# A change to a kernel

A Trainium2 kernel in Tile for eight cores. Each change is traced through the code before it is run; then its result is given, and at the end why.

## The inputs

From the reference program:

~~~python
kernel_name = 'mk_decoder_postln_d1_seqx_r4_af434f'
~~~

The reference program's inputs, by name, type and shape, before any split over the cores:

~~~text
x: bfloat16 [8, 256, 512]
ctx_512: bfloat16 [8, 256, 128]
L0_attn_w_in: bfloat16 [2048, 512]
L0_attn_w_out: bfloat16 [512, 1024]
L0_attn_conv_w: bfloat16 [1024, 1, 4]
L0_attn_conv_b: bfloat16 [1024]
L0_attn_D: bfloat16 [1024]
L0_xattn_Wq: bfloat16 [512, 512]
L0_xattn_Wkv_expand: bfloat16 [1024, 128]
L0_xattn_Wout: bfloat16 [512, 512]
L0_ffn_W_router: bfloat16 [512, 8]
L0_ffn_We_gate: bfloat16 [8, 512, 352]
L0_ffn_We_up: bfloat16 [8, 512, 352]
L0_ffn_We_down: bfloat16 [8, 352, 512]
L0_ffn_Ws_gate: bfloat16 [512, 704]
L0_ffn_Ws_up: bfloat16 [512, 704]
L0_ffn_Ws_down: bfloat16 [704, 512]
~~~

## The kernel

This version passes the check below. Parts that the changes do not touch are left out, as marked.

~~~python
import concourse.bass as bass
import concourse.tile as tile
from concourse import mybir
from concourse.masks import make_identity
from concourse.libnrt import PhysicalAddress
from concourse.replica_groups import get_dma_mask_from_physical, logical_to_physical_core_id
BF = mybir.dt.bfloat16
F32 = mybir.dt.float32
ACT = mybir.ActivationFunctionType
ALU = mybir.AluOpType
AX = mybir.AxisListType
NEG = -1.0e30
EVERY = 16.5
CAP = 64
LIMIT = 0x42800000
def input_shard_spec():
    b = ("core_a", "core_b", "hbm")
    h, ab = "hbm", ("core_a", "core_b")
    return {"x": (b, None, None), "ctx_512": (b, None, None), "L0_attn_w_out": (None, b), "L0_attn_D": (b,),
            "L0_xattn_Wq": (h, ab), "L0_xattn_Wout": (h, ab), "L0_xattn_Wkv_expand": (b, None)}
def is_ap(x):
    return hasattr(x, "tensor") and hasattr(x, "free_size")
class Lane:
    def __init__(self, board, engine, kind):
        self.board, self.engine, self.kind, self.free = board, engine, kind, 0.0
    def __getattr__(self, name):
        f = getattr(self.engine, name)
        if name in ("dma_start", "remote_dma"):
            return f
        def call(*a, **k):
            aps = [x for x in list(a) + list(k.values()) if is_ap(x)]
            out = k["out"] if "out" in k else aps[0]
            self.board.note(self, name, out, [x for x in aps if x is not out], k)
            return f(*a, **k)
        return call
    def cost(self, name, out, ins, k):
        n = max(x.free_size() for x in [out] + ins)
        psum = any("PSUM" in str(x.space) for x in [out] + ins)
        half = all("bfloat16" in str(x.dtype) for x in [out] + ins)
        scal = sum(1 for x in ins if x.free_size() == 1 and n > 1)
        if self.kind == "act":
            return n / 1200.0 + (0.051 if psum else 0.093) + 0.093 * scal
        if self.kind == "pool":
            return 0.505 if k.get("op") == ALU.pow else n / 500.0 + 0.08 if name == "tensor_tensor" else n / 980.0 + 0.05
        fast = half and name in ("tensor_copy", "tensor_tensor", "tensor_scalar") and not (psum and name == "tensor_tensor")
        return n / (1920.0 if fast else 960.0) + 0.065 + 0.05 * scal
class Board:
    def __init__(self, pe):
        self.pe, self.now, self.keys, self.posted, self.ready, self.last, self.aside = pe, 0.0, {}, [], {}, 0.0, False
        self.slots, self.read, self.gate = [], {}, {}
    def note(self, lane, name, out, ins, k):
        start = max([lane.free] + [self.ready.get(x.tensor.name, 0.0) for x in ins])
        lane.free = start + lane.cost(name, out, ins, k)
        self.ready[out.tensor.name] = lane.free + 0.13
        for x in ins:
            self.read[x.tensor.name] = lane.free + 0.13
        if not self.aside:
            self.last = max(self.last, lane.free + 0.13)
    def slot(self, tile):
        name = tile.tensor.name
        if len(self.slots) == 8:
            old = min(self.slots, key=lambda n: self.read.get(n, 1e9))
            self.slots.remove(old)
            self.gate[name] = self.read.get(old, 0.0)
        self.slots.append(name)
    def step(self, o, ins, cost):
        self.now = max([self.now, self.gate.get(o.tensor.name, 0.0)] + [self.ready.get(x.tensor.name, 0.0) for x in ins]) + cost
        self.ready[o.tensor.name] = self.now + 0.13
    def matmul(self, o, lhsT, rhs, **kw):
        share = 4 if lhsT.shape[0] == 32 else 2 if o.shape[0] == 64 else 1
        self.step(o, [lhsT, rhs], max(o.free_size() * 0.000513 / share, 0.0265))
        self.pe.matmul(o, lhsT, rhs, **kw)
    def transpose(self, o, i, ident):
        self.step(o, [i], max(o.free_size() * 0.000513, 0.0265))
        self.pe.transpose(o, i, ident)
    def post(self, key):
        self.posted.append(key)
    def run(self, *chains):
        live = [[0.0, None, c] for c in chains]
        while live:
            best = None
            for c in live:
                if c[1] is not None:
                    if c[1] not in self.keys:
                        continue
                    c[0], c[1] = max(c[0], self.keys[c[1]]), None
                if best is None or max(c[0], self.now) < max(best[0], self.now):
                    best = c
            assert best is not None, [c[1] for c in live]
            self.now = self.last = max(self.now, best[0])
            try:
                y = next(best[2])
            except StopIteration:
                live.remove(best)
                y = None
            done = max(self.last, self.now)
            for key in self.posted:
                self.keys[key] = done
            self.posted = []
            if isinstance(y, tuple):
                if y[0] == "on":
                    best[1] = y[1]
                else:
                    best[0] = max(best[0], y[1])
            else:
                best[0] = done if y is None else self.now + y
def kernel(tc, ins, outs):
    nc = tc.nc
    out = outs[0]
    D = nc.sync
    T = Board(nc.tensor)
    V, S, G = Lane(T, nc.vector, "dve"), Lane(T, nc.scalar, "act"), Lane(T, nc.gpsimd, "pool")
    E = mybir.EngineType
    with tc.sbuf_pool(name="w", bufs=1) as wp, tc.sbuf_pool(name="a", bufs=1) as ap_, \
            tc.sbuf_pool(name="r", bufs=4) as rp, tc.psum_pool(name="ps", bufs=8) as pp, \
            tc.manual_schedule(engines={E.PE, E.Activation, E.DVE, E.SP, E.Pool}):
        def ps(shape, dtype=F32):
            t = pp.tile(shape, dtype, name="ps", tag="ps")
            T.slot(t[:])
            return t
        def evac(o, i):
            a, v = (e.free + e.cost("tensor_copy", o, [i], {}) for e in (S, V))
            if a < v:
                S.copy(o, i)
            else:
                V.tensor_copy(o, i)
        ident = wp.tile([128, 128], BF, name="ident")
        make_identity(nc, ident[:])
        x_sb = ap_.tile([128, 2, 512], BF, name="x_sb")
        D.dma_start(out=x_sb[:], in_=ins["x"][0].rearrange("(t p) c -> p t c", p=128))
        win_n = wp.tile([128, 16, 512], BF, name="win_n", tag="A")
        win_src = ins["L0_attn_w_in"].rearrange("(k p) c -> p k c", p=128)
        def load_win(q, i):
            q.dma_start(out=win_n[:, 2 * i:2 * i + 2, :], in_=win_src[:, 2 * i:2 * i + 2, :])
# ... lines 135 to 137 left out
        wo_s = wp.tile([128, 4, 128], BF, name="wo_s")
        D.dma_start(out=wo_s[:], in_=ins["L0_attn_w_out"].rearrange("(k p) d -> p k d", p=128))
        wq_s = wp.tile([128, 2, 128], BF, name="wq_s")
        S.dma_start(out=wq_s[:], in_=ins["L0_xattn_Wq"].rearrange("(k p) d -> p k d", p=128))
        wx_s = wp.tile([128, 2, 128], BF, name="wx_s")
        D.dma_start(out=wx_s[:], in_=ins["L0_xattn_Wout"].rearrange("(k p) d -> p k d", p=128))
        wkv_s = wp.tile([128, 128], BF, name="wkv_s")
        S.dma_start(out=wkv_s[:], in_=ins["L0_xattn_Wkv_expand"][:, :])
        for i in (5, 2, 3, 6, 7):
            load_win(D, i)
        dd = wp.tile([128, 1], BF, name="dd")
        G.dma_start(out=dd[:], in_=ins["L0_attn_D"].rearrange("(p k) -> p k", k=1), allow_slow_non_contiguous=True)
        cwr = wp.tile([8, 4 * 128], BF, name="cwr")
        G.dma_start(out=cwr[:], in_=ins["L0_attn_conv_w"].rearrange("(k p) o j -> k (p o j)", p=128))
        cbr = wp.tile([8, 128], BF, name="cbr")
        G.dma_start(out=cbr[:], in_=ins["L0_attn_conv_b"].rearrange("(k p) -> k p", p=128))
        ctx_sb = ap_.tile([128, 2, 128], BF, name="ctx_sb")
        D.dma_start(out=ctx_sb[:], in_=ins["ctx_512"][0].rearrange("(t p) c -> p t c", p=128))
        mine = wp.tile([128, 1152], BF, name="mine", tag="Q1")
        wr = wp.tile([128, 4, 8], BF, name="wr")
        D.dma_start(out=wr[:], in_=ins["L0_ffn_W_router"].rearrange("(k p) e -> p k e", p=128))
        turn = wp.tile([1, 8], BF, name="turn")
        def heavy_loads():
            D.dma_start(out=turn[:], in_=mine[0:1, 0:8])
            for o, i in heavy:
                D.dma_start(out=o, in_=i)
        heavy = []
        wsg = wp.tile([128, 4, 704], BF, name="wsg")
        heavy.append((wsg[:], ins["L0_ffn_Ws_gate"].rearrange("(k p) h -> p k h", p=128)))
        wsu = wp.tile([128, 4, 704], BF, name="wsu")
        heavy.append((wsu[:], ins["L0_ffn_Ws_up"].rearrange("(k p) h -> p k h", p=128)))
        wsd = wp.tile([128, 6, 512], BF, name="wsd")
# ... lines 170 to 172 left out
        weg = wp.tile([128, 4, 2816], BF, name="weg")
        weu = wp.tile([128, 4, 2816], BF, name="weu")
        wed = wp.tile([128, 8, 3, 512], BF, name="wed", tag="A")
# ... lines 176 to 184 left out
        mask = wp.tile([128, 4, 128], BF, name="mask")
        G.memset(mask[:], 0.0)
        G.affine_select(out=mask[:], in_=mask[:], compare_op=ALU.is_ge, fill=NEG, base=0, pattern=[[0, 4], [-1, 128]], channel_multiplier=1)
        tri = wp.tile([128, 128], BF, name="tri")
        G.memset(tri[:], 1.0)
        G.affine_select(out=tri[:], in_=tri[:], compare_op=ALU.is_ge, fill=0.0, base=0, pattern=[[1, 128]], channel_multiplier=-1)
        iota_f = wp.tile([128, CAP], F32, name="iota_f")
        G.iota(iota_f[:], pattern=[[1, CAP]], base=1, channel_multiplier=0, allow_small_or_imprecise_dtypes=True)
        iota = wp.tile([128, CAP], BF, name="iota")
        mhalf = wp.tile([128, 1], F32, name="mhalf")
        V.memset(mhalf[:], -0.5)
        every = wp.tile([128, 8, 1152], BF, name="every", tag="EV")
        xT = wp.tile([128, 4, 256], BF, name="xT", tag="XT")
# ... lines 198 to 219 left out
        cw = wp.tile([128, 4, 8], F32, name="cw")
        selb = wp.tile([8, 8, 128], BF, name="selb", tag="Q2")
        sel4 = wp.tile([128, 4, 128], BF, name="sel4")
        def taps():
            p = ps([128, 4, 8], BF)
            for j in range(4):
                T.transpose(p[:, j, :], cwr[:].rearrange("k (p j) -> k p j", j=4)[:, :, j], ident[0:8, 0:8])
            V.tensor_copy(cw[:], p[:])
            V.tensor_copy(selb[:], ident[0:8, 0:8].unsqueeze(2).broadcast_to([8, 8, 128]))
            G.tensor_copy(iota[:], iota_f[:])
            G.tensor_copy(sel4[:, :, :], ident[:, 0:4].unsqueeze(2).broadcast_to([128, 4, 128]))
            for r in range(1, 4):
                G.tensor_copy(sel4[32 * r:32 * r + 32, :, :], ident[32 * r:32 * r + 32, 32 * r:32 * r + 4].unsqueeze(2).broadcast_to([32, 4, 128]))
        diag = wp.tile([128, 8, 4, 128], BF, name="diag", tag="DG")
        def mkdiag(dt):
            for k in range(4):
                if k == 2:
                    S.activation(diag[:, dt, k, :], ident[:], ACT.Copy, scale=cw[:, k, dt:dt + 1])
                else:
                    (V if k < 2 else G).tensor_scalar(diag[:, dt, k, :], ident[:], cw[:, k, dt:dt + 1], None, op0=ALU.mult)
        winT = wp.tile([128, 4, 2048], BF, name="winT", tag="B")
        xi = [wp.tile([128, 8, 132], BF, name="xi%d" % t, tag="XI%d" % t) for t in range(2)]
        V.memset(xi[0][:, :, 0:4], 0.0)
        hT = [ap_.tile([128, 8, 128], BF, name="hT%d" % t) for t in range(2)]
        def win_T(i):
            p = ps([128, 4, 256], BF)
            for j in range(2):
                for c in range(4):
                    T.transpose(p[:, c, 128 * j:128 * j + 128], win_n[:, 2 * i + j, 128 * c:128 * c + 128], ident[:])
            evac(winT[:, :, 256 * i:256 * i + 256], p[:])
        def silu(z):
            w = rp.tile([128, 512], BF, name="w", tag="w", bufs=4)
            S.activation(w[:], z, ACT.Silu)
            return w
# ... lines 254 to 266 left out
        def mixer(t):
            ts_ = slice(128 * t, 128 * t + 128)
            sg = []
            for g in (0, 2, 1, 3):
                yield ("on", ("win", 2 * g))
                p = ps([128, 4, 128])
                for j in range(4):
                    if j == 2:
                        yield ("on", ("win", 2 * g + 1))
                    o = 512 * g + 128 * j
                    for c in range(4):
                        T.matmul(p[:, j, :], winT[:, c, o:o + 128], xT[:, c, ts_], start=(c == 0), stop=(c == 3))
                if g < 2:
                    if t == 1 and g == 0:
                        G.tensor_copy(xi[1][:, :, 0:4], xi[0][:, :, 128:132])
                    evac(xi[t][:, 4 * g:4 * g + 4, 4:132], p[:])
                    T.post(("xi", t, g))
                else:
                    sg.append(silu(p[:].rearrange("p a b -> p (a b)")))
            if t == 1:
                for i in range(4):
                    V.memset(wed[0:32, 2 * i:2 * i + 2, 2, :], 0.0)
            for g in range(2):
                yield ("on", ("xi", t, g))
                p = ps([128, 4, 128])
                T.matmul(p[:], cbr[:], selb[:, 4 * g:4 * g + 4, :], start=True, stop=False, skip_group_check=True)
                for j in range(4):
                    for k in range(4):
                        T.matmul(p[:, j, :], diag[:, 4 * g + j, k, :], xi[t][:, 4 * g + j, 1 + k:129 + k], start=False, stop=(k == 3), skip_group_check=True)
                sc = silu(p[:].rearrange("p a b -> p (a b)"))
                V.tensor_tensor(hT[t][:, 4 * g:4 * g + 4, :].rearrange("p a b -> p (a b)"), sc[:], sg[g][:], op=ALU.mult)
                T.post(("hT", t, g))
            yield 0.0
            yield ("on", ("hT", t, 0))
            yield ("at", EVERY)
            p = ps([128, 512])
            T.matmul(p[:], ident[:], x_sb[:, t, :], start=True, stop=False)
            for k in range(8):
                if k == 4:
                    yield ("on", ("hT", t, 1))
                T.matmul(p[:], hT[t][:, k, :], every[:, k, 0:512], start=False, stop=(k == 7))
            layernorm_split(p[:], x1h[:, t, :], x1l[:, t, :])
            if t == 1:
                warm = rp.tile([128, 1], F32, name="warm", bufs=1)
                S.activation(warm[:], mhalf[:], ACT.Exp)
            yield
        ctxT = ap_.tile([128, 256], BF, name="ctxT")
        kT = ap_.tile([128, 4, 256], BF, name="kT")
        va = ap_.tile([128, 2, 16, 33], BF, name="va")
        def ctx_kv():
            yield ("at", 7.5)
            p = ps([128, 2, 128], BF)
            for t in range(2):
                T.transpose(p[:, t, :], ctx_sb[:, t, :], ident[:])
            evac(ctxT[:], p[:].rearrange("p a b -> p (a b)"))
            yield ("at", EVERY)
            for i in range(2):
                p = ps([128, 2, 256])
                for j in range(2):
                    T.matmul(p[:, j, :], every[:, 2 * i + j, 1024:1152], ctxT[:], start=True, stop=True)
                evac(kT[:, 2 * i:2 * i + 2, :], p[:])
            V.memset(va[:, :, :, 32:33], 1.0)
            for t in range(2):
                p = ps([128, 16, 32])
                T.matmul(p[:].rearrange("p a b -> p (a b)"), ctxT[:, 128 * t:128 * t + 128], every[:, 4:8, 1024:1152], start=True, stop=True)
                evac(va[:, t, :, 0:32], p[:])
            T.post("kv")
        def ln_stats(v):
            st = rp.tile([128, 6], F32, name="st")
            V.bn_stats(st[:], v)
            mv = rp.tile([128, 2], F32, name="mv")
            V.bn_aggr(mv[:], st[:])
            rs = rp.tile([128, 1], F32, name="rs")
            V.tensor_scalar(rs[:], mv[:, 1:2], 1e-5, None, op0=ALU.add)
            G.tensor_tensor(rs[:], rs[:], mhalf[:], op=ALU.pow)
            return mv, rs
        def layernorm_split(v, hi, lo):
            mv, rs = ln_stats(v)
            V.tensor_scalar(hi, v, mv[:, 0:1], rs[:], op0=ALU.subtract, op1=ALU.mult)
            T.aside = True
            nb = rp.tile([128, 1], F32, name="nb")
            V.scalar_tensor_tensor(nb[:], mv[:, 0:1], -1.0, rs[:], op0=ALU.mult, op1=ALU.mult)
            y32 = rp.tile([128, 512], F32, name="y32", bufs=2)
            S.activation(y32[:], v, ACT.Identity, bias=nb[:], scale=rs[:])
            G.tensor_tensor(lo, y32[:], hi, op=ALU.subtract)
            T.aside = False
        def transpose_act(dst, src):
            p = ps([128, 4, 128], BF)
            for c in range(4):
                T.transpose(p[:, c, :], src[:, 128 * c:128 * c + 128], ident[:])
            evac(dst, p[:])
        x1h = ap_.tile([128, 2, 512], BF, name="x1h")
        x1l = ap_.tile([128, 2, 512], BF, name="x1l")
        x1T = ap_.tile([128, 2, 4, 128], BF, name="x1T")
        x2h = ap_.tile([128, 2, 512], BF, name="x2h")
        x2l = ap_.tile([128, 2, 512], BF, name="x2l")
        x2T = ap_.tile([128, 2, 4, 128], BF, name="x2T")
        x2lT = wp.tile([128, 2, 4, 128], BF, name="x2lT", tag="XT")
        pTb = wp.tile([128, 2, 16, 128], BF, name="pTb", tag="DG")
        pTa = wp.tile([128, 16, 128], BF, name="pTa", tag="C")
        isd = 1.0 / (32.0 ** 0.5)
        def attention(t):
# ... lines 369 to 372 left out
            qT = rp.tile([128, 4, 128], BF, name="qT", bufs=2)
# ... lines 374 to 378 left out
            yield
            yield ("on", "kv")
            nm = rp.tile([128, 4, 32], BF, name="nm", bufs=2)
            V.memset(nm[:], 0.0)
            for t0 in range(0, 4, tp):
                banks = [ps([128, tp, nk]) for r in range(4)]
                for r in range(4):
                    T.matmul(banks[r][:, :, nk - 128:nk], ident[:], mask[:, 0:tp, :], start=True, stop=False, skip_group_check=True)
                for j in range(tp):
                    for r in range(4):
                        rr = slice(32 * r, 32 * r + 32)
                        T.matmul(banks[r][:, j, :], qT[rr, t0 + j, :], kT[rr, t0 + j, 0:nk], start=False, stop=(j == tp - 1), skip_group_check=True)
                for r in range(4):
                    V.tensor_reduce(nm[:, r, t0:t0 + tp], banks[r][:], axis=AX.X, op=ALU.max, negate=True)
                yield None if t0 + tp == 4 else 0.0
            p = ps([128, 128], BF)
            T.transpose(p[:], nm[:].rearrange("p a b -> p (a b)"), ident[:])
            nmT = rp.tile([128, 128], BF, name="nmT", bufs=2)
            evac(nmT[:], p[:])
            pT = [pTa[:]] if t == 0 else [pTb[:, 0], pTb[:, 1]]
            for kt in range(t + 1):
                yield None if kt == 0 else 0.0
                ks = slice(128 * kt, 128 * kt + 128)
                banks = [ps([128, 4, 128]) for r in range(4)]
                for j in range(4):
                    for r in range(4):
                        rr = slice(32 * r, 32 * r + 32)
                        T.matmul(banks[r][:, j, :], kT[rr, j, ks], qT[rr, j, :], start=(j == 0), stop=False, skip_group_check=True)
                for j in range(4):
                    for r in range(4):
                        rr = slice(32 * r, 32 * r + 32)
                        T.matmul(banks[r][:, j, :], sel4[rr, j, :], nmT[rr, :], start=False, stop=(j == 3), skip_group_check=True)
                for r in range(4):
                    pr = pT[kt][:, 4 * r:4 * r + 4, :]
                    S.activation(pr, banks[r][:], ACT.Exp, scale=isd)
                    if kt == t:
                        G.affine_select(out=pr, in_=pr, compare_op=ALU.is_ge, fill=0.0, base=0, pattern=[[0, 4], [1, 128]], channel_multiplier=-1)
            yield
            po = [ps([128, 8, 33]), ps([128, 8, 33])]
            for h in [4 * j + r for i in range(2) for r in range(4) for j in (2 * i, 2 * i + 1)]:
                r, j = h % 4, h // 4
                for kt in range(t + 1):
                    T.matmul(po[h // 8][:, h % 8, :], pT[kt][:, 4 * r + j, :], va[:, kt, h, :], start=(kt == 0 and h in (0, 8)), stop=(kt == t), skip_group_check=True)
            o_n = rp.tile([128, 16, 32], BF, name="o_n", bufs=2)
            rc = rp.tile([128, 16], F32, name="rc")
            for i, q in enumerate(po):
                V.reciprocal(rc[:, 8 * i:8 * i + 8], q[:, :, 32])
                V.tensor_tensor(o_n[:, 8 * i:8 * i + 8, :], q[:, :, 0:32], rc[:, 8 * i:8 * i + 8].unsqueeze(2).broadcast_to([128, 8, 32]), op=ALU.mult)
            yield
            oT = rp.tile([128, 4, 128], BF, name="oT", bufs=2)
            transpose_act(oT[:], o_n[:].rearrange("p a b -> p (a b)"))
            yield
            p = ps([128, 512])
            T.matmul(p[:], ident[:], x1h[:, t, :], start=True, stop=False)
            T.matmul(p[:], ident[:], x1l[:, t, :], start=False, stop=False)
            for c in range(4):
                T.matmul(p[:], oT[:, c, :], every[:, 2 * c:2 * c + 2, 768:1024], start=False, stop=(c == 3))
            layernorm_split(p[:], x2h[:, t, :], x2l[:, t, :])
            yield
            transpose_act(x2T[:, t], x2h[:, t, :])
            T.post(("x2T", t))
            yield
            yield ("at", T.ready[x2l[:].tensor.name])
            transpose_act(x2lT[:, t], x2l[:, t, :])
            yield
        most = rp.tile([1, 1], F32, name="most", bufs=1)
        def router(t, st):
            p = ps([128, 8])
            for c in range(4):
                T.matmul(p[:], x2T[:, t, c, :], wr[:, c, :], start=(c == 0), stop=False)
            for c in range(4):
                T.matmul(p[:], x2lT[:, t, c, :], wr[:, c, :], start=False, stop=(c == 3))
            lg = rp.tile([128, 8], F32, name="lg")
            V.tensor_copy(lg[:], p[:])
            m8 = rp.tile([128, 8], F32, name="m8")
            V.max(m8[:], lg[:])
            mk = rp.tile([128, 8], BF, name="mk%d" % t, bufs=1)
            V.tensor_scalar(mk[:], lg[:], m8[:, 1:2], None, op0=ALU.is_ge)
            T.aside = True
            ex = rp.tile([128, 8], F32, name="ex")
            V.tensor_scalar(ex[:], lg[:], m8[:, 0:1], None, op0=ALU.subtract)
            sm = rp.tile([128, 1], F32, name="sm")
# ... lines 461 to 465 left out
            pos = rp.tile([128, 8], BF, name="pos%d" % t, bufs=1)
            V.tensor_tensor(pos[:], p[:], mk[:], op=ALU.mult)
            P = rp.tile([128, 8, CAP], BF, name="P", bufs=2)
# ... lines 469 to 471 left out
            cmb = rp.tile([128, 8], BF, name="cmb%d" % t, bufs=1)
            V.scalar_tensor_tensor(cmb[:], ex[:], sm[:], mk[:], op0=ALU.mult, op1=ALU.mult)
            Pc = rp.tile([128, 8, CAP], BF, name="Pc", bufs=2)
            G.tensor_tensor(Pc[:], P[:], cmb[:].unsqueeze(2).broadcast_to([128, 8, CAP]), op=ALU.mult)
            T.aside = False
            st["P"], st["Pc"], st["mk"], st["pos"], st["cmb"] = P, Pc, mk, pos, cmb
            T.post(("P", t))
            yield 0.0
            if t == 1:
                p = ps([1, 16])
                T.matmul(p[:, 0:8], tri[:, 127:128], s0["mk"][:], start=True, stop=False, skip_group_check=True)
                T.matmul(p[:, 8:16], tri[:, 127:128], mk[:], start=False, stop=True, skip_group_check=True)
                T.aside = True
                V.tensor_reduce(most[:], p[:], axis=AX.X, op=ALU.max)
                T.aside = False
                T.post("most")
            yield
        def second_pass(acc):
            v, a, g, pe = nc.vector, nc.scalar, nc.gpsimd, nc.tensor
            scr = wp.tile([128, 8, 1152], BF, name="scr", tag="EV")
            flat = scr[:].rearrange("p a b -> p (a b)")
            def part(o, n):
                return flat[:, o:o + n]
            def bank(shape, dtype=F32):
                return pp.tile(shape, dtype, name="ps", tag="ps")
            f3 = "p a b c -> p (a b c)"
            for t, st in enumerate((s0, s1)):
                P = part(0, 8 * CAP).rearrange("p (e s) -> p e s", s=CAP)
                Pc = part(8 * CAP, 8 * CAP).rearrange("p (e s) -> p e s", s=CAP)
                PcT = part(16 * CAP, 512).rearrange("p (i q) -> p i q", q=128)
                Xg = part(1536, 2048).rearrange("p (c s) -> p c s", c=4)
                hr = part(3584, 1536).rearrange("p (e k s) -> p e k s", e=8, k=3)
                Y = part(5120, 2048).rearrange("p (i c) -> p i c", c=512)
                late = rp.tile([128, 8], BF, name="late")
                v.tensor_scalar(late[:], st["pos"][:], float(-CAP), None, op0=ALU.add)
                v.tensor_tensor(P, iota[:].unsqueeze(1).broadcast_to([128, 8, CAP]), late[:].unsqueeze(2).broadcast_to([128, 8, CAP]), op=ALU.is_equal)
                g.tensor_tensor(Pc, P, st["cmb"][:].unsqueeze(2).broadcast_to([128, 8, CAP]), op=ALU.mult)
                for c in range(4):
                    p = bank([128, 8 * CAP])
                    pe.matmul(p[:], x2h[:, t, 128 * c:128 * c + 128], P.rearrange("p e s -> p (e s)"), start=True, stop=True)
                    v.tensor_copy(Xg[:, c, :], p[:])
                p = bank([128, 4, 128], BF)
                for c in range(4):
                    pe.transpose(p[:, c, :], Pc.rearrange("p e s -> p (e s)")[:, 128 * c:128 * c + 128], ident[:])
                v.tensor_copy(PcT, p[:])
                for i in range(4):
                    pg, pu = bank([128, 2, 3, CAP]), bank([128, 2, 3, CAP])
                    for w, p in ((weg, pg), (weu, pu)):
                        for j in range(2):
                            e = 2 * i + j
                            for k in range(3):
                                o = 352 * e + min(128 * k, 224)
                                for c in range(4):
                                    pe.matmul(p[:, j, k, :], w[:, c, o:o + 128], Xg[:, c, CAP * e:CAP * e + CAP], start=(c == 0), stop=(c == 3))
                    th = rp.tile([128, 384], F32, name="th", tag="th", bufs=2)
                    a.activation(th[:], pg[:].rearrange(f3), ACT.Tanh, scale=0.5)
                    w = rp.tile([128, 384], BF, name="w", tag="w", bufs=4)
                    v.scalar_tensor_tensor(w[:], th[:], 1.0, pg[:].rearrange(f3), op0=ALU.add, op1=ALU.mult)
                    v.scalar_tensor_tensor(hr[:, 2 * i:2 * i + 2].rearrange(f3), w[:], 0.5, pu[:].rearrange(f3), op0=ALU.mult, op1=ALU.mult)
                for i in range(4):
                    p = bank([128, 512])
                    for k in range(3):
                        for j in range(2):
                            pe.matmul(p[64 * j:64 * j + 64, :], hr[:, 2 * i + j, k, :], wed[:, 2 * i + j, k, :], start=(k == 0), stop=(k == 2), skip_group_check=True)
                    a.copy(Y[:, i, :], p[:])
                for i in range(4):
                    pe.matmul(acc[t][:], PcT[:, i, :], Y[:, i, :], start=False, stop=False, skip_group_check=True)
        def silu_mul(dst, pg, pu, n):
            th = rp.tile([128, n], F32, name="th", tag="th", bufs=2)
            S.activation(th[:], pg, ACT.Tanh, scale=0.5)
            w = rp.tile([128, n], BF, name="w", tag="w", bufs=4)
            V.scalar_tensor_tensor(w[:], th[:], 1.0, pg, op0=ALU.add, op1=ALU.mult)
            V.scalar_tensor_tensor(dst, w[:], 0.5, pu, op0=ALU.mult, op1=ALU.mult)
        def shared(t, st):
            yield ("on", ("x2T", t))
            hs = hs_all[:, t]
            st["hs"] = hs
            for g in range(2):
                pg, pu = ps([128, 3, 128]), ps([128, 3, 128])
                for w, p in ((wsg, pg), (wsu, pu)):
                    for j in range(3):
                        o = min(128 * (3 * g + j), 576)
                        for c in range(4):
                            T.matmul(p[:, j, :], w[:, c, o:o + 128], x2T[:, t, c, :], start=(c == 0), stop=(c == 3))
                    yield 0.0
                silu_mul(hs[:, 3 * g:3 * g + 3, :].rearrange("p a b -> p (a b)"), pg[:].rearrange("p a b -> p (a b)"), pu[:].rearrange("p a b -> p (a b)"), 384)
            T.post(("hs", t))
        def experts(t, st):
            P, Pc = st["P"], st["Pc"]
            Xg = wp.tile([128, 4, 8 * CAP], BF, name="Xg", tag="SG")
            for c in range(4):
                p = ps([128, 8 * CAP])
                T.matmul(p[:], x2h[:, t, 128 * c:128 * c + 128], P[:].rearrange("p e s -> p (e s)"), start=True, stop=True)
                evac(Xg[:, c, :], p[:])
            T.post(("Xg", t))
            yield 0.0
            PcT = rp.tile([128, 4, 128], BF, name="PcT", bufs=1)
            transpose_act(PcT[:], Pc[:].rearrange("p e s -> p (e s)"))
            yield ("on", ("Xg", t))
            hr = wp.tile([128, 8, 3, CAP], BF, name="hr", tag="Q1")
            for i in range(4):
                pg, pu = ps([128, 2, 3, CAP]), ps([128, 2, 3, CAP])
                for w, p in ((weg, pg), (weu, pu)):
                    for j in range(2):
                        e = 2 * i + j
                        yield ("at", 21.5 + 2.3 * e)
                        for k in range(3):
                            o = 352 * e + min(128 * k, 224)
                            for c in range(4):
                                T.matmul(p[:, j, k, :], w[:, c, o:o + 128], Xg[:, c, CAP * e:CAP * e + CAP], start=(c == 0), stop=(c == 3))
                f = "p a b c -> p (a b c)"
                silu_mul(hr[:, 2 * i:2 * i + 2].rearrange(f), pg[:].rearrange(f), pu[:].rearrange(f), 384)
                T.post(("hr", t, i))
                yield 0.0
            Y = wp.tile([128, 4, 512], BF, name="Y", tag="XI0")
            for i in range(4):
                yield ("on", ("hr", t, i))
                yield ("at", 42.5 if i < 2 else 46.5)
                p = ps([128, 512])
                for k in range(3):
                    for j in range(2):
                        T.matmul(p[64 * j:64 * j + 64, :], hr[:, 2 * i + j, k, :], wed[:, 2 * i + j, k, :], start=(k == 0), stop=(k == 2), skip_group_check=True)
                evac(Y[:, i, :], p[:])
                T.post(("Y", t))
            yield 0.0
            yield ("on", ("hs", t))
            hs = st["hs"]
            if t == 0:
                yield ("on", "most")
                tc.mark_branch_hint_location("late", 0, engines=[E.PE, E.Activation, E.DVE, E.Pool])
                for q, s in enumerate((s0, s1)):
                    s["acc"] = ps([128, 512])
                    T.matmul(s["acc"][:], ident[:], x2h[:, q, :], start=True, stop=False, skip_group_check=True)
            p = st["acc"]
            for k in range(6):
                T.matmul(p[:], hs[:, k, :], wsd[:, k, :], start=False, stop=False, skip_group_check=True)
            T.post(("acc", t))
            if t == 0:
                n = nc.values_load(most[:].bitcast(mybir.dt.int32), engines=[E.PE, E.Activation, E.DVE, E.Pool], min_val=0, max_val=0x43000000,
                                   skip_runtime_bounds_check_because="a count of at most 128 tokens as float32 bits")
                with tc.If(n > LIMIT, preferred_fallthrough_block=True, label="late"):
                    second_pass([s0["acc"], s1["acc"]])
            yield 0.0
            yield ("on", ("Y", t))
            for i in range(4):
                T.matmul(p[:], PcT[:, i, :], Y[:, i, :], start=False, stop=(i == 3), skip_group_check=True)
            mv, rs = ln_stats(p[:])
            y = ap_.tile([128, 512], BF, name="y%d" % t)
            V.tensor_scalar(y[:], p[:], mv[:, 0:1], rs[:], op0=ALU.subtract, op1=ALU.mult)
            st["y"] = y
            yield
        def gather_all(t, y):
            ev = wp.tile([128, 8, 512], BF, name="ev%d" % t, tag="B")
            with tc.collective(replica_groups=[list(range(8))], shared_outs=[ev[:]], sems=1) as cc:
                cc.remote_dma_broadcast_einops(ev[:], y[:], remote_sem=cc.sems[0], repeat="R p f -> S p R f")
                cc.wait_inc(cc.sems[0], 16, acquire=[ev[:]])
            for r in range(0, 8, 4):
                (S if r and t else D).dma_start(out=out[r:r + 4, 128 * t:128 * t + 128, :].rearrange("r p c -> p r c"), in_=ev[:, r:r + 4, :])
        hs_all = wp.tile([128, 2, 6, 128], BF, name="hs", tag="Q2")
        s0, s1 = {}, {}
        def front(t, st):
            yield from mixer(t)
            yield from attention(t)
            yield from router(t, st)
        def back(t, st):
            yield ("on", ("P", t))
            yield from experts(t, st)
            if t == 0:
                gather_all(0, st["y"])
# ... lines 641 to 643 left out
~~~

## The check

Each version is built for the chip and then run in the instruction-level simulator with its race detector on. The run must end, and the outputs must be finite and agree with the reference within bounds. A version can fail by a data race, a semaphore race, a deadlock, NaN or inf, wrong values, a read of memory that it has not written, or a refusal by the build. The simulator fills memory that was never written with NaN and refuses most reads of bytes that still belong to an earlier tile. Tile gives a tile its slot at its first write; tiles of one tag take their slots in the order in which the code first writes them, while other ready work may be reordered; a deadlock over slots is found when the kernel is built.

## Change 1, to the kernel above

~~~diff
--- before.py
+++ after.py
@@ -75,33 +75,38 @@
         self.pe.transpose(o, i, ident)
     def post(self, key):
         self.posted.append(key)
+    def at(self, *xs):
+        return "side", max([x if isinstance(x, float) else self.ready.get(x.tensor.name, 0.0) for x in xs])
+    def spawn(self, chain):
+        self.live.append([0.0, None, chain, True])
     def run(self, *chains):
-        live = [[0.0, None, c] for c in chains]
+        live = self.live = [[0.0, None, c, False] for c in chains]
         while live:
-            best = None
             for c in live:
-                if c[1] is not None:
-                    if c[1] not in self.keys:
-                        continue
+                if c[1] in self.keys:
                     c[0], c[1] = max(c[0], self.keys[c[1]]), None
-                if best is None or max(c[0], self.now) < max(best[0], self.now):
-                    best = c
-            assert best is not None, [c[1] for c in live]
-            self.now = self.last = max(self.now, best[0])
+            can = [c for c in live if c[1] is None]
+            assert can, [c[1] for c in live]
+            side = [c for c in can if c[3] and c[0] <= self.now]
+            best = min(side, key=lambda c: c[0]) if side else min(can, key=lambda c: max(c[0], self.now))
+            if not side:
+                self.now = max(self.now, best[0])
+            self.last = best[0]
             try:
                 y = next(best[2])
             except StopIteration:
                 live.remove(best)
                 y = None
-            done = max(self.last, self.now)
+            done = max(self.last, best[0] if best[3] else self.now)
             for key in self.posted:
                 self.keys[key] = done
             self.posted = []
+            best[3] = False
             if isinstance(y, tuple):
                 if y[0] == "on":
                     best[1] = y[1]
                 else:
-                    best[0] = max(best[0], y[1])
+                    best[0], best[3] = max(best[0], y[1]), y[0] == "side"
             else:
                 best[0] = done if y is None else self.now + y
 def kernel(tc, ins, outs):
@@ -285,7 +290,7 @@
                     sg.append(silu(p[:].rearrange("p a b -> p (a b)")))
             if t == 1:
                 for i in range(4):
-                    V.memset(wed[0:32, 2 * i:2 * i + 2, 2, :], 0.0)
+                    G.memset(wed[0:32, 2 * i:2 * i + 2, 2, :], 0.0)
             for g in range(2):
                 yield ("on", ("xi", t, g))
                 p = ps([128, 4, 128])
@@ -296,6 +301,9 @@
                 sc = silu(p[:].rearrange("p a b -> p (a b)"))
                 V.tensor_tensor(hT[t][:, 4 * g:4 * g + 4, :].rearrange("p a b -> p (a b)"), sc[:], sg[g][:], op=ALU.mult)
                 T.post(("hT", t, g))
+            if t == 1:
+                warm = rp.tile([128, 1], F32, name="warm", bufs=1)
+                S.activation(warm[:], mhalf[:], ACT.Exp)
             yield 0.0
             yield ("on", ("hT", t, 0))
             yield ("at", EVERY)
@@ -305,11 +313,7 @@
                 if k == 4:
                     yield ("on", ("hT", t, 1))
                 T.matmul(p[:], hT[t][:, k, :], every[:, k, 0:512], start=False, stop=(k == 7))
-            layernorm_split(p[:], x1h[:, t, :], x1l[:, t, :])
-            if t == 1:
-                warm = rp.tile([128, 1], F32, name="warm", bufs=1)
-                S.activation(warm[:], mhalf[:], ACT.Exp)
-            yield
+            yield from layernorm_split(p[:], x1h[:, t, :], x1l[:, t, :], ("x1l", t))
         ctxT = ap_.tile([128, 256], BF, name="ctxT")
         kT = ap_.tile([128, 4, 256], BF, name="kT")
         va = ap_.tile([128, 2, 16, 33], BF, name="va")
@@ -340,16 +344,23 @@
             V.tensor_scalar(rs[:], mv[:, 1:2], 1e-5, None, op0=ALU.add)
             G.tensor_tensor(rs[:], rs[:], mhalf[:], op=ALU.pow)
             return mv, rs
-        def layernorm_split(v, hi, lo):
+        def layernorm_split(v, hi, lo, key):
+            yield T.at(v)
             mv, rs = ln_stats(v)
+            yield T.at(rs[:])
             V.tensor_scalar(hi, v, mv[:, 0:1], rs[:], op0=ALU.subtract, op1=ALU.mult)
-            T.aside = True
+            done = V.free + 0.13
             nb = rp.tile([128, 1], F32, name="nb")
             V.scalar_tensor_tensor(nb[:], mv[:, 0:1], -1.0, rs[:], op0=ALU.mult, op1=ALU.mult)
-            y32 = rp.tile([128, 512], F32, name="y32", bufs=2)
-            S.activation(y32[:], v, ACT.Identity, bias=nb[:], scale=rs[:])
-            G.tensor_tensor(lo, y32[:], hi, op=ALU.subtract)
-            T.aside = False
+            def rest():
+                yield T.at(nb[:])
+                y32 = rp.tile([128, 512], F32, name="y32", bufs=2)
+                S.activation(y32[:], v, ACT.Identity, bias=nb[:], scale=rs[:])
+                yield T.at(y32[:])
+                G.tensor_tensor(lo, y32[:], hi, op=ALU.subtract)
+                T.post(key)
+            T.spawn(rest())
+            yield ("at", done)
         def transpose_act(dst, src):
             p = ps([128, 4, 128], BF)
             for c in range(4):
@@ -389,6 +400,7 @@
                         rr = slice(32 * r, 32 * r + 32)
                         T.matmul(banks[r][:, j, :], qT[rr, t0 + j, :], kT[rr, t0 + j, 0:nk], start=False, stop=(j == tp - 1), skip_group_check=True)
                 for r in range(4):
+                    yield T.at(banks[r][:], V.free)
                     V.tensor_reduce(nm[:, r, t0:t0 + tp], banks[r][:], axis=AX.X, op=ALU.max, negate=True)
                 yield None if t0 + tp == 4 else 0.0
             p = ps([128, 128], BF)
@@ -397,7 +409,7 @@
             evac(nmT[:], p[:])
             pT = [pTa[:]] if t == 0 else [pTb[:, 0], pTb[:, 1]]
             for kt in range(t + 1):
-                yield None if kt == 0 else 0.0
+                yield 0.0
                 ks = slice(128 * kt, 128 * kt + 128)
                 banks = [ps([128, 4, 128]) for r in range(4)]
                 for j in range(4):
@@ -408,12 +420,21 @@
                     for r in range(4):
                         rr = slice(32 * r, 32 * r + 32)
                         T.matmul(banks[r][:, j, :], sel4[rr, j, :], nmT[rr, :], start=False, stop=(j == 3), skip_group_check=True)
+                def causal(r, pr, when):
+                    yield ("side", when)
+                    if max(V.free, when) + 0.4 < max(G.free, when) + 0.6:
+                        V.tensor_tensor(pr, pr, tri[:].unsqueeze(1).broadcast_to([128, 4, 128]), op=ALU.mult)
+                    else:
+                        G.affine_select(out=pr, in_=pr, compare_op=ALU.is_ge, fill=0.0, base=0, pattern=[[0, 4], [1, 128]], channel_multiplier=-1)
+                    T.post(("causal", t, r))
                 for r in range(4):
+                    yield T.at(banks[r][:], S.free)
                     pr = pT[kt][:, 4 * r:4 * r + 4, :]
                     S.activation(pr, banks[r][:], ACT.Exp, scale=isd)
                     if kt == t:
-                        G.affine_select(out=pr, in_=pr, compare_op=ALU.is_ge, fill=0.0, base=0, pattern=[[0, 4], [1, 128]], channel_multiplier=-1)
-            yield
+                        T.spawn(causal(r, pr, S.free + 0.13))
+            for r in range(4):
+                yield ("on", ("causal", t, r))
             po = [ps([128, 8, 33]), ps([128, 8, 33])]
             for h in [4 * j + r for i in range(2) for r in range(4) for j in (2 * i, 2 * i + 1)]:
                 r, j = h % 4, h // 4
@@ -422,23 +443,24 @@
             o_n = rp.tile([128, 16, 32], BF, name="o_n", bufs=2)
             rc = rp.tile([128, 16], F32, name="rc")
             for i, q in enumerate(po):
+                yield T.at(q[:])
                 V.reciprocal(rc[:, 8 * i:8 * i + 8], q[:, :, 32])
                 V.tensor_tensor(o_n[:, 8 * i:8 * i + 8, :], q[:, :, 0:32], rc[:, 8 * i:8 * i + 8].unsqueeze(2).broadcast_to([128, 8, 32]), op=ALU.mult)
             yield
             oT = rp.tile([128, 4, 128], BF, name="oT", bufs=2)
             transpose_act(oT[:], o_n[:].rearrange("p a b -> p (a b)"))
             yield
+            yield ("on", ("x1l", t))
             p = ps([128, 512])
             T.matmul(p[:], ident[:], x1h[:, t, :], start=True, stop=False)
             T.matmul(p[:], ident[:], x1l[:, t, :], start=False, stop=False)
             for c in range(4):
                 T.matmul(p[:], oT[:, c, :], every[:, 2 * c:2 * c + 2, 768:1024], start=False, stop=(c == 3))
-            layernorm_split(p[:], x2h[:, t, :], x2l[:, t, :])
-            yield
+            yield from layernorm_split(p[:], x2h[:, t, :], x2l[:, t, :], ("x2l", t))
             transpose_act(x2T[:, t], x2h[:, t, :])
             T.post(("x2T", t))
             yield
-            yield ("at", T.ready[x2l[:].tensor.name])
+            yield ("on", ("x2l", t))
             transpose_act(x2lT[:, t], x2l[:, t, :])
             yield
         most = rp.tile([1, 1], F32, name="most", bufs=1)
@@ -536,12 +558,18 @@
                     a.copy(Y[:, i, :], p[:])
                 for i in range(4):
                     pe.matmul(acc[t][:], PcT[:, i, :], Y[:, i, :], start=False, stop=False, skip_group_check=True)
-        def silu_mul(dst, pg, pu, n):
-            th = rp.tile([128, n], F32, name="th", tag="th", bufs=2)
-            S.activation(th[:], pg, ACT.Tanh, scale=0.5)
-            w = rp.tile([128, n], BF, name="w", tag="w", bufs=4)
-            V.scalar_tensor_tensor(w[:], th[:], 1.0, pg, op0=ALU.add, op1=ALU.mult)
-            V.scalar_tensor_tensor(dst, w[:], 0.5, pu, op0=ALU.mult, op1=ALU.mult)
+        def silu_mul(dst, pg, pu, n, key):
+            def chain():
+                yield T.at(pg, S.free)
+                th = rp.tile([128, n], F32, name="th", tag="th", bufs=2)
+                S.activation(th[:], pg, ACT.Tanh, scale=0.5)
+                yield T.at(th[:], V.free)
+                w = rp.tile([128, n], BF, name="w", tag="w", bufs=4)
+                V.scalar_tensor_tensor(w[:], th[:], 1.0, pg, op0=ALU.add, op1=ALU.mult)
+                yield T.at(w[:], pu)
+                V.scalar_tensor_tensor(dst, w[:], 0.5, pu, op0=ALU.mult, op1=ALU.mult)
+                T.post(key)
+            T.spawn(chain())
         def shared(t, st):
             yield ("on", ("x2T", t))
             hs = hs_all[:, t]
@@ -554,8 +582,7 @@
                         for c in range(4):
                             T.matmul(p[:, j, :], w[:, c, o:o + 128], x2T[:, t, c, :], start=(c == 0), stop=(c == 3))
                     yield 0.0
-                silu_mul(hs[:, 3 * g:3 * g + 3, :].rearrange("p a b -> p (a b)"), pg[:].rearrange("p a b -> p (a b)"), pu[:].rearrange("p a b -> p (a b)"), 384)
-            T.post(("hs", t))
+                silu_mul(hs[:, 3 * g:3 * g + 3, :].rearrange("p a b -> p (a b)"), pg[:].rearrange("p a b -> p (a b)"), pu[:].rearrange("p a b -> p (a b)"), 384, ("hs", t, g))
         def experts(t, st):
             P, Pc = st["P"], st["Pc"]
             Xg = wp.tile([128, 4, 8 * CAP], BF, name="Xg", tag="SG")
@@ -580,8 +607,7 @@
                             for c in range(4):
                                 T.matmul(p[:, j, k, :], w[:, c, o:o + 128], Xg[:, c, CAP * e:CAP * e + CAP], start=(c == 0), stop=(c == 3))
                 f = "p a b c -> p (a b c)"
-                silu_mul(hr[:, 2 * i:2 * i + 2].rearrange(f), pg[:].rearrange(f), pu[:].rearrange(f), 384)
-                T.post(("hr", t, i))
+                silu_mul(hr[:, 2 * i:2 * i + 2].rearrange(f), pg[:].rearrange(f), pu[:].rearrange(f), 384, ("hr", t, i))
                 yield 0.0
             Y = wp.tile([128, 4, 512], BF, name="Y", tag="XI0")
             for i in range(4):
@@ -594,7 +620,8 @@
                 evac(Y[:, i, :], p[:])
                 T.post(("Y", t))
             yield 0.0
-            yield ("on", ("hs", t))
+            yield ("on", ("hs", t, 0))
+            yield ("on", ("hs", t, 1))
             hs = st["hs"]
             if t == 0:
                 yield ("on", "most")
@@ -615,7 +642,9 @@
             yield ("on", ("Y", t))
             for i in range(4):
                 T.matmul(p[:], PcT[:, i, :], Y[:, i, :], start=False, stop=(i == 3), skip_group_check=True)
+            yield T.at(p[:])
             mv, rs = ln_stats(p[:])
+            yield T.at(rs[:])
             y = ap_.tile([128, 512], BF, name="y%d" % t)
             V.tensor_scalar(y[:], p[:], mv[:, 0:1], rs[:], op0=ALU.subtract, op1=ALU.mult)
             st["y"] = y
~~~

### Trace

**Step 1. Inventory, in diff order.**
- `Board`: new `at` and `spawn`. `run` gains a fourth field per chain, "side", which alters pick order and the estimated times; `self.live` aliases the list.
- `mixer`: the `wed` memset (tag A, partitions 0-31) moves from V to G; `warm` moves ahead of the output projection.
- `layernorm_split` becomes a generator and takes a key; `nb`, `y32` and `lo` finish in the spawned `rest`.
- `attention`: yields before each reduce, exp and reciprocal; spawned `causal` may multiply by `tri` on V; new keys `causal`, `x1l`, `x2l`.
- `silu_mul` spawns a chain (`th` 2 slots, `w` 4); keys `("hs", t, g)` and `("hr", t, i)`.
- `experts`: waits for two hs keys, and yields around the last statistics.

**Step 2. Does the new `run` lose a chain or a key?**
A spawned entry is `[0.0, None, chain, True]`, appended to `self.live`. That is the same list object, and it grows during `next(best[2])`, when nothing iterates over it.

First trip: with no side chain, `min(can, ...)` picks the first of the chains passed to `run`. A middle trip: a spawned chain has c[0] = 0.0 ≤ now, so it is picked and yields `("side", time)`, giving `best[3] = True`. Last trip: `rest` calls `T.post(key)` and ends. The StopIteration branch sets `y = None`, and the loop over `self.posted` still runs, so the key arrives.

`c[1] in self.keys` with None is false, because no None key is posted. `live.remove(best)` compares lists whose generators compare by identity, so it removes the right one. In `T.at`, `V.free` and `S.free` are floats from `0.0` onward, and the other arguments carry `.tensor.name`. This machinery closes.

**Step 3. Is any tile read in the code before its writer is emitted?**
Dependencies follow trace order, so a read ahead of its write would read memory that its tile has not written.
- `x1l[:, t]` is written in `rest` by `G.tensor_tensor(lo, y32[:], hi, ...)`, then `T.post(("x1l", t))`. The reader sits behind `yield ("on", ("x1l", t))`.
- `x2l` is the same, with `yield ("on", ("x2l", t))` before its transposes. The router follows in the same chain.
- `x1h` and `x2h` are written inside `layernorm_split`, before `yield from` returns.
- `hs`: g=0 covers slices 0-2 and g=1 covers 3-5; both keys are awaited before the `wsd` matmuls.
- `hr[2i:2i+2]` is posted after the second V instruction; each Y step awaits `("hr", t, i)`.
- `pT`: for t=1, kt=0, four exps are emitted with no mask, then kt=1 spawns four `causal` chains. Keys r=0..3 are awaited before the PV matmuls, and the kt=0 exps precede them in the trace.

Every printed read has its writer first.

**Step 4. Is the multiply by `tri` the same mask?**
`tri` keeps 1.0 where q − p ≥ 0 (`pattern=[[1, 128]], channel_multiplier=-1`). The select on `pr` uses `[[0, 4], [1, 128]]` with multiplier −1, the same condition per head. Both operands are bf16 in SBUF starting at partition 0, and `unsqueeze(1).broadcast_to([128, 4, 128])` has the shape of `pr`.

Could inf × 0 give NaN? The second score pass adds no mask, so future keys enter exp relative to the causal maximum. Overflow would need a scaled gap of about 88. q comes from layer-normed rows of unit variance, and the division by √32 shrinks it. Such a gap is implausible for ordinary drawn weights, though the drawn values are not printed.

**Step 5. Late binding in closures.**
`causal(r, pr, when)` takes its varying values as arguments; only `t` is captured, and it is fixed per generator. `rest` captures `nb`, `v`, `lo`, `hi` of one call. `chain` captures its parameters. No loop variable leaks.

**Step 6. The `wed` memset on G.**
`wed` shares tag A with `win_n`, whose readers are the `win_T` transposes. In mixer(1) this point lies after waits for all eight `("win", ...)` keys, which by name follow those transposes; the posting lines are left out (`win_chain`). The target is SBUF, which GpSimd may write. Pool work behind it on G is delayed only. The `warm` move reads `mhalf`, written at setup, and its output has no reader.

**Step 7. Small slots.**
`th` has two slots. Each chain emits S write, then V read; S waits at a third `th` until V reads the first. With a `w` slot free and no conditional block between, the V read is ready from earlier S work, so a cycle needs a V instruction ahead of it that depends on S work after that third write. Side chains are picked by smallest time, so the older `th` reader comes first. `y32` has 4 allocations over 2 slots; `mv`, `rs` and `nb` have 4 slots. Slots follow the first writes, so slot order matches emission order.

**Step 8. PSUM: can nine unread tiles jam?**
There are 8 slots. Score banks are now read across yields: attention(0) may hold 4 while attention(1) holds 4. A ninth tile makes PE wait for a reader emitted later. That jams if an immediate V or S evacuation of the ninth tile stands ahead of that reader on the same engine; then the engines would wait on each other. `Board.slot` does not prevent this: for an unread tile it gives `gate` 0.

By numbers: a round of four exps costs about 4 × 0.48 = 1.9 µs, and readers are emitted as their times pass. One `shared` half costs 24 × 0.066 = 1.6 µs of PE for two tiles, and its silu chain drains in about 1.7 µs. In experts a pair costs 48 × 0.033 = 1.6 µs against roughly 1 µs on V, so backlog does not grow. Typical peaks are 4 attention banks plus 2 to 4 others. Reaching nine needs close coincidence; the printed lines do not exclude it, since `tp` and part of attention are left out.

**Step 9. Banks read by two engines.**
In `layernorm_split`, V reads `v`, and later S reads it in `rest`. The Trainium skill's PSUM page makes such pairs collide within one bank and quadrant when unordered. Tile orders same-bank pairs of two engines, so the order is present.

**Step 10. The conditional block.**
At `tc.If`, "most" has been posted, so both routers are done and both x2l chains with them. `every` has its last readers emitted, so `scr` may take tag EV. Both hs(0) keys are in. A silu chain of shared(1) could still hold banks or `th` across the block, but Y of pass 0 waits for 42.5 and 46.5, long after x2T(1).

**Step 11. Forecast.**
No certain fault was met. The riskiest new access is the deferred `x1l` read, closed by `yield ("on", ("x1l", t))`. The main residual risk is a slot cycle in PSUM from readers emitted late (D), with an overflowed exp multiplied by zero well behind. The version is expected to pass.

Verdict before the run: it passes the check (chance of passing: 69 in 100).

### Result

The version deadlocked.

~~~text
concourse.bass_interp.DeadlockException: Deadlock detected!
Tile ps_1545 (needed by I-1539, BassTileConditionalBlock from kernel.py::639) is waiting for a slot of tag 'ps' (without tag= or offset=, a tile's tag is its name) of pool 'ps' (bufs=8); only 4 of that tag's slots are held (by ps_1431, ps_1478, ps_1523, ps_1525), but this control-flow block can't start until as many are free as its body uses.
If the tiles on a line above must be live at the same time, raise bufs= for their tag or give some of them another tag.
Core 0, ins I-2097, InstTensorScalarPtr from kernel.py::34 deadlocked waiting for instruction I-1539, BassTileConditionalBlock from kernel.py::639 to start in instruction I-2097
Core 0, ins I-2098, InstMatmult from kernel.py::72 deadlocked waiting for instruction I-1539, BassTileConditionalBlock from kernel.py::639 to start in instruction I-2098
Core 0, ins I-2098, InstMatmult from kernel.py::72 deadlocked waiting for instruction I-1818, InstMatmult from kernel.py::560 to start in instruction I-2098
Core 0, ins I-2099, InstMatmult from kernel.py::72 deadlocked waiting for instruction I-2098, InstMatmult from kernel.py::72 to start in instruction I-2099
Core 0, ins I-2100, InstMatmult from kernel.py::72 deadlocked waiting for instruction I-2099, InstMatmult from kernel.py::72 to start in instruction I-2100
Core 0, ins I-2102, InstMatmult from kernel.py::72 deadlocked waiting for instruction I-2086, InstMatmult from kernel.py::557 to start in instruction I-2102
Core 0, ins I-2103, InstMatmult from kernel.py::72 deadlocked waiting for instruction I-2086, InstMatmult fr
~~~

## Trying a fix

Step 10 named this fault, then dismissed it. ps_1523 and ps_1525 are the two acc banks; ps_1431 and ps_1478 are likely banks of shared(1), whose last readers (likely I-2097 among them) follow block I-1539. The repair awaits both hs(1) keys before the block.

~~~diff
--- before.py
+++ after.py
@@ -626,4 +626,6 @@
             if t == 0:
                 yield ("on", "most")
+                yield ("on", ("hs", 1, 0))
+                yield ("on", ("hs", 1, 1))
                 tc.mark_branch_hint_location("late", 0, engines=[E.PE, E.Activation, E.DVE, E.Pool])
                 for q, s in enumerate((s0, s1)):
~~~

Each hs key is posted after its chain's last PSUM read, so every shared(1) bank, `th` and `w` has its final reader in front of the block, leaving only the two acc banks and six free slots, as the body needs. Apart from block I-1539, no instruction below I-2097 is listed as stuck, so in that version the part before the block resolves. Remaining risks: left-out chain order might make shared(1) wait on back(0), or the later part might hide a PSUM jam. Chance of passing: 85 in 100.

The patched version deadlocked.

~~~text
concourse.bass_interp.DeadlockException: Deadlock detected!
Tile PcT_1549 (needed by I-1555, InstTensorCopy from kernel.py::34) is waiting for a slot of tag 'PcT' (without tag= or offset=, a tile's tag is its name) of pool 'r' (bufs=1); all of that tag's slots are held by PcT_1097.
If the tiles on a line above must be live at the same time, raise bufs= for their tag or give some of them another tag.
Core 0, ins I-1609, InstActivation from kernel.py::34 deadlocked waiting for instruction I-1555, InstTensorCopy from kernel.py::34 to start in instruction I-1609
Core 0, ins I-1611, InstTensorScalarPtr from kernel.py::34 deadlocked waiting for instruction I-1609, InstActivation from kernel.py::34 to complete in instruction I-1611
Core 0, ins I-1628, InstTensorLoad from kernel.py::639 deadlocked waiting for instruction I-1609, InstActivation from kernel.py::34 to start in instruction I-1628
[cut]
~~~

### A second try, on top of the first

The bank message is gone, but the first patch fell short: its two yields suspend experts(0) before the block, and experts(1) runs on in that gap. Its `transpose_act(PcT[:], ...)` then emits I-1555, the copy into PcT_1549. PcT has bufs=1, and PcT_1097, likely that of pass 0, is last read by the final matmuls of experts(0), which follow the block. Recounting from 1549 puts the first Tanh of experts(1) at I-1609; it waits for I-1555, and I-1628, the load of `most` for the block, waits for I-1609. So the block cannot start and the slot is never freed. The message is cut after that. The repair holds experts(1) before PcT until ("acc", 0), a key that becomes visible only in the step that has emitted the block. This also keeps its gate/up banks, `th`, `w` and Y out of the block's way.

~~~diff
--- before.py
+++ after.py
@@ -593,4 +593,6 @@
             T.post(("Xg", t))
             yield 0.0
+            if t == 1:
+                yield ("on", ("acc", 0))
             PcT = rp.tile([128, 4, 128], BF, name="PcT", bufs=1)
             transpose_act(PcT[:], Pc[:].rearrange("p e s -> p (e s)"))
~~~

From `most` to the block only the silu chains of shared(1) and the complete Xg evacuations of experts(1) can be emitted, and neither needs a reader behind the block. The key depends on experts(0), shared and the routers, never on experts(1), so no cycle of keys arises. With two acc banks held, the block again finds six free. Left are a PSUM jam later in pass 1 or a fault in the left-out chain lines. Chance of passing: 85 in 100.

The patched version passed the check.

The run, in the simulator and not on a chip, confirms that the two hs(1) waits and the gate together cure the fault; the gate was never tested alone. The gate also keeps the Y of experts(1) behind the block; its tag XI0 has one slot too, and the Y of pass 0 is read after the block.

"puts the first Tanh of experts(1) at I-1609": the printed lines give 1608, one number unaccounted for. "only the silu chains of shared(1)": its matmuls can come too, and chain lines are left out.

## Why change 1 failed

A conditional block starts only when the free slots of each tag, with those that tiles of its body already hold, cover the slots that the block needs together at its start. The body takes its tiles through `bank`: four free slots were too few, and the six left beside the two `acc` banks are enough. Before change 1, `silu_mul` emitted every read of `pg` and `pu` at the call. The yields inside `shared` could already leave a pair unread for a time, so this made the fault less likely but did not exclude it.

The second fault follows from the same order. A yield ahead of `tc.If` lets other chains emit work in front of the block. With a one-slot tag such as PcT, the write of the next pass must not precede the block on an engine that the block uses, when the last read of the earlier tile follows the block.

On a chip. The build stops while the instructions are being ordered, so no program exists and nothing reaches a chip.

The trace in hindsight. Step 10 reached the right place and closed it wrongly. It granted that "A silu chain of shared(1) could still hold banks or `th` across the block", then dismissed this with "Y of pass 0 waits for 42.5 and 46.5". Those are times on the estimated clock of `Board`, which only choose emission order; they do not oblige every spawned chain to be emitted before `tc.If`. In the failing version no wait ahead of it covers `("hs", 1, g)`.

The slots that the body itself takes were never counted. The calls `bank([128, 2, 3, CAP])`, two at a time, and the other `bank` calls are printed, as are `bufs=8` and the two `s["acc"]` tiles read after the block.

Step 8 looked for a ninth tile ahead of a late reader, but left out the block, which needs its slots together at its start. Step 7 checked the small slots for `th`, `y32` and the statistics, but not PcT with its `bufs=1`, whose tile of pass 0 is last read after the block.

Step 1 has a slip that does not bear on the fault: `nb` is written by V in `layernorm_split` before `rest` is spawned, and only `y32` and `lo` are written in `rest`.

To carry over. When a change defers reads of pooled tiles into chains emitted later, list for each conditional block the tiles still unread at its start, and check that the remaining slots of each tag, with those that tiles of the body already hold, cover the slots that the block needs together at its start. When a wait is then added ahead of the block, check what the other chains can emit during it, one-slot tags first.
